# A change to a kernel

A Trainium2 kernel in Tile for eight cores. Each change is traced through the code before it is run; then its result is given, and at the end why.

## The inputs

From the reference program:

~~~python
kernel_name = 'mk_seq_postln_d1_jaxref_r4_a902ff'
_drawn_inputs = setup_float32
def setup_float32(seed: int=0):
    np.random.seed(seed)
    _w = jnp.asarray
    def _L0_attn_setup():
        import jax, jax.numpy as jnp
        import numpy as np
        DIM = 256
        N_HEADS = 16
        HEAD_DIM = DIM // N_HEADS
        SCALE = HEAD_DIM ** (-0.5)
        key = jax.random.key(0)
        k1, k2, k3 = jax.random.split(key, 3)
        x = jax.random.normal(k1, (4, 512, DIM), dtype=jnp.float32)
        w_qkv = jax.random.normal(k2, (DIM, 3 * DIM), dtype=jnp.float32) * DIM ** (-0.5)
        w_proj = jax.random.normal(k3, (DIM, DIM), dtype=jnp.float32) * DIM ** (-0.5)
        b_proj = jnp.zeros((DIM,), dtype=jnp.float32)
        return {'x': x, 'w_qkv': w_qkv, 'w_proj': w_proj, 'b_proj': b_proj}
    _L0_attn_in = _L0_attn_setup()
    def _L0_ffn_setup():
        import jax, jax.numpy as jnp
        import numpy as np
        B, C, D = (2, 512, 256)
        I = 512
        E, K = (8, 2)
        CF = 1.25
        key = jax.random.key(0)
        k1, k2, k3, k4 = jax.random.split(key, 4)
        scale = 0.02
        return {'hidden_states': jax.random.normal(k1, (B, C, D), jnp.float32), 'Wg': jax.random.normal(k2, (E, D), jnp.float32) * scale, 'W1': jax.random.normal(k3, (E, D, 2 * I), jnp.float32) * scale, 'W2': jax.random.normal(k4, (E, I, D), jnp.float32) * scale}
    _L0_ffn_in = _L0_ffn_setup()
    _d = {'L0_attn_x': _L0_attn_in['x'], 'L0_attn_w_qkv': _L0_attn_in['w_qkv'], 'L0_attn_w_proj': _L0_attn_in['w_proj'], 'L0_attn_b_proj': _L0_attn_in['b_proj'], 'L0_ffn_Wg': _L0_ffn_in['Wg'], 'L0_ffn_W1': _L0_ffn_in['W1'], 'L0_ffn_W2': _L0_ffn_in['W2']}
    _x0 = _d['L0_attn_x']
    _d['L0_attn_x'] = jax.random.normal(jax.random.fold_in(jax.random.key(0), 1), (32, 512, 256), dtype=_x0.dtype)
    del _x0
    return _d
def setup_float32(seed=0):
    import zlib
    import numpy as np
    out = dict(_drawn_inputs(seed))
    spreads = {'L0_attn_b_proj': (0.0, 0.1)}
    factors = {'L0_ffn_Wg': 3.652, 'L0_ffn_W1': 3.188, 'L0_ffn_W2': 3.181}
    for name, (base, spread) in spreads.items():
        noise = np.random.default_rng([zlib.crc32(name.encode()), seed]).standard_normal(out[name].shape)
        drawn = base * np.exp(spread * noise) if base else spread * noise
        out[name] = jnp.asarray(drawn.astype(out[name].dtype))
    for name, factor in factors.items():
        out[name] = (out[name] * factor).astype(out[name].dtype)
    return out
def setup_inputs():
    return {k: jnp.asarray(v).astype(jnp.bfloat16) for k, v in setup_float32(0).items()}
~~~

## The kernel

This version passes the check below. Parts that the changes do not touch are left out, as marked.

~~~python
from concourse import mybir, bass
from concourse.bass import IndirectOffsetOnAxis
from concourse.ap import dram_disjoint_views
from concourse.libnrt import PhysicalAddress
from concourse.replica_groups import get_dma_mask_from_physical, logical_to_physical_core_id
BF = mybir.dt.bfloat16
F32 = mybir.dt.float32
I32 = mybir.dt.int32
U32 = mybir.dt.uint32
AF = mybir.ActivationFunctionType
ALU = mybir.AluOpType
AX = mybir.AxisListType
ET = mybir.EngineType
EPS = 1e-5
# ... lines 15 to 29 stand in the diff
WHY = "the value is clamped or a count where it is made"
def input_shard_spec():
    return {"L0_attn_x": (("core_a", "core_b", "hbm"), None, None)}
def kernel(tc, ins, outs):
    nc = tc.nc
    x_d = ins["L0_attn_x"]
    wqkv_d = ins["L0_attn_w_qkv"]
    wp_d = ins["L0_attn_w_proj"]
    bp_d = ins["L0_attn_b_proj"]
    wg_d = ins["L0_ffn_Wg"]
# ... lines 40 to 44 left out
    cp = st.enter_context(tc.sbuf_pool(name="const", bufs=1))
    ps = st.enter_context(tc.tile_pool(name="ps", bufs=1, space=bass.MemoryType.PSUM))
    dr = st.enter_context(tc.tile_pool(name="dr", bufs=1, space=bass.MemoryType.DRAM))
    def pm(shape, dt=F32):
        return ps.tile(shape, dt, tag="m", bufs=3, name="m")
    V, G, S, P = nc.vector, nc.gpsimd, nc.scalar, nc.tensor
    def rsqrt(out_, var, n, pool):
        hv = pool.tile([128, n], F32, name="hv", bufs=2)
        V.tensor_scalar(hv[:], var, EPS, None, op0=ALU.add)
        sh = pool.tile([128, n], I32, name="sh", bufs=2)
        V.tensor_scalar(sh[:], hv[:].bitcast(I32), 1, None, op0=ALU.arith_shift_right)
        V.tensor_scalar(hv[:], hv[:], -0.5, None, op0=ALU.mult)
        y = pool.tile([128, n], F32, name="yn", bufs=2)
        V.tensor_scalar(y[:].bitcast(I32), sh[:], -1.0, 1597463007.0, op0=ALU.mult, op1=ALU.add)
        yield
        for i in range(3):
            t = pool.tile([128, n], F32, name="tn", bufs=2)
            V.tensor_tensor(t[:], y[:], y[:], op=ALU.mult)
# ... lines 63 to 68 stand in the diff
    load_x(0)
    wq_raw = cp.tile([128, 2, 768], BF, name="wq_raw")
    nc.scalar.dma_start(out=wq_raw[:], in_=wqkv_d.rearrange("(c p) f -> p c f", p=128))
    for b in range(1, NB):
        load_x(b)
    wp_pad = cp.tile([128, 4, 264], BF, name="wp_pad")
    G.memset(wp_pad[:], 0.0)
# ... lines 76 to 78 left out
    bias = cp.tile([128, 256], BF, name="bias")
    bT = cp.tile([128, 2], BF, name="bT")
    for j in range(4):
        for m in range(2):
            nc.scalar.dma_start(out=wp_pad[32 * j:32 * j + 16, 2 * m:2 * m + 2, 0:256], in_=wp_v[j // 2][j % 2][:, m])
# ... lines 84 to 93 stand in the diff
                        axis=AX.XY, op=ALU.add)
    v_aug = [cp.tile([128, 4, 16, 32], BF, name=f"v_aug{b}") for b in range(2)]
    for b in range(2):
        G.memset(v_aug[b][:], 1.0)
    upper = cp.tile([128, 128], BF, name="upper")
    G.memset(upper[:], 0.0)
    G.affine_select(out=upper[:], in_=upper[:], compare_op=ALU.is_ge, fill=1.0, base=0,
                    pattern=[[-1, 128]], channel_multiplier=1)
    ones = cp.tile([128, 128], BF, name="ones")
    V.memset(ones[:], 1.0)
    it = cp.tile([128, 8], I32, name="it")
    G.iota(it[:], pattern=[[-1, 8]], base=8, channel_multiplier=0)
# ... lines 106 to 108 left out
    V.tensor_scalar(i8[:], w8[:], -1.0, 8.0, op0=ALU.mult, op1=ALU.add)
    er = cp.tile([128, 8], F32, name="er")
# ... lines 111 to 119 stand in the diff
    tri = cp.tile([128, 8, 8], F32, name="tri")
    V.tensor_scalar(tri[:], itr[:], 0.0, None, op0=ALU.is_gt)
# ... lines 122 to 130 stand in the diff
    den = cp.tile([128, 8, 32], F32, name="den")
    oh = [cp.tile([128, NT, 8], F32, name=f"oh{k}") for k in range(2)]
    slot = cp.tile([128, NT, 8], F32, name="slot")
    tidx = cp.tile([128, NT, 8], U32, name="tidx")
    tval = cp.tile([128, NT, 8], F32, name="tval")
# ... lines 136 to 153 stand in the diff
        for c in range(2):
            t = pm([128, 8], BF)
            P.transpose(t[:], wg_raw[:, 128 * c:128 * c + 128], ident[0:8, 0:8])
            V.tensor_copy(wgT[:, c, :], t[:])
        yield 500
        for g in range(4):
            t = pm([128, 2, 128], BF)
            for c in range(2):
                P.transpose(t[:, c, :], wp_pad[:, g, 128 * c:128 * c + 128], ident[:])
# ... lines 163 to 170 left out
        t = pm([1, 8])
        for c in range(2):
            P.matmul(t[:], lhsT=bT[:, c:c + 1], rhs=wgT[:, c, :], start=c == 0, stop=c == 1)
        V.tensor_copy(brow[:], t[:])
        t = pm([128, 8])
        for c in range(2):
            P.matmul(t[:], lhsT=ones[:], rhs=wgT[:, c, :], start=c == 0, stop=c == 1)
        V.tensor_scalar(swg[:], t[:], -1.0, None, op0=ALU.mult)
# ... lines 179 to 185 stand in the diff
        for e, r in enumerate(rr):
            i = nc.sync.dma_start(out=xviews[u][e][bass.ds(r, 128), :], in_=zero[:])
            tc.declare_no_dep(i.ins, group=f"scatter{u}{tag}", reason="no assignment has a slot there")
    def weights():
        for e in range(8):
            for c in range(2):
                yield wall[:, e, 1024 * c:1024 * c + 1024], w1_d[e][128 * c:128 * c + 128, :]
            yield wall[:, e, 2048:3072].rearrange("p (c d) -> p c d", c=4), w2_d[e].rearrange("(c p) d -> p c d", p=128)
    weight_pieces = list(weights())
    def load_weights(n=1):
        for dst, src in [weight_pieces.pop(0) for _ in range(min(n, len(weight_pieces)))]:
            i = G.dma_start(out=dst, in_=src)
            if "qk" in T:
                tc.add_manual_dep(i.ins, T["qk"].ins.name, SYNC, reason="small transfers stay quick")
    T = {"guard": False}
    def few(n, g):
        return g if T["guard"] else n
    def prep_items(b):
        def xt():
            xT = ap.tile([128, 2, 512], BF, name="xT", bufs=few(3, 1))
            T["xT", b] = xT
            for c in range(2):
# ... lines 208 to 214 stand in the diff
            t = pm([128, 2, 256])
            for s in range(2):
                for c in range(2):
                    P.matmul(t[:, s, :], lhsT=xT[:, c, 128 * (k + s):128 * (k + s) + 128], rhs=wq_raw[:, c, 512:768],
# ... lines 219 to 221 left out
        def q(m):
# ... lines 223 to 225 left out
            for c in range(2):
                P.matmul(t[:], lhsT=wq_raw[:, c, 128 * m:128 * m + 128], rhs=T["xT", b][:, c, :], start=c == 0, stop=c == 1)
                yield 512
            V.tensor_copy(T["q", b][:, m, :], t[:])
        def k(m):
            if m == 0:
                T["k", b] = ap.tile([128, 8, 512], BF, name="k", bufs=2)
            t = pm([128, 512])
            for c in range(2):
# ... lines 235 to 243 stand in the diff
    queue = []
    dq = []
    late = []
    def need(*key):
        while not T.get(key):
            assert dq, key
            small()
    def small(n=1):
        while dq and n > 0:
            try:
                next(dq[0])
                n -= 1
            except StopIteration:
                dq.pop(0)
# ... lines 258 to 265 left out
    def run(*gens):
        for g in gens:
            for _ in g:
                pass
    def prep_guard(b):
        xT = T["xT", b]
# ... lines 272 to 309 left out
    def attention(b, plan, guard=False):
# ... lines 311 to 336 left out
        def normalise(b, g, aa, dd):
# ... lines 338 to 353 left out
            def scale():
# ... lines 355 to 376 left out
        def scores(g, kc, pr):
            if True:
                sc = ps.tile([128, 2, 512], F32, tag="sc", bufs=2, name="sc")
                for jj in range(2):
                    if guard:
                        rows, gq, gk = slice(32 * (2 * pr + jj), 32 * (2 * pr + jj) + 32), g, g
                    else:
                        rows, gq, gk = slice(64 * jj, 64 * jj + 64), g // 2, 2 * g + pr
# ... lines 385 to 389 left out
        for s, (g, kc) in enumerate(steps):
# ... lines 391 to 406 left out
            if plan.get("drain") == s:
# ... lines 408 to 415 left out
    def tail_items(b, tag=""):
        def residual():
            xb = ap.tile([128, 4, 256], F32, name="xb", bufs=1)
            G.tensor_tensor(xb[:], x_sb[b][:], bias[:].unsqueeze(1).to_broadcast([128, 4, 256]), op=ALU.add)
            T["xb", b] = xb
            yield 0
        def proj(k):
            n = 4 * b + k
            xT = T["xT", b]
            y = pm([128, 264])
            for g in range(4):
                P.matmul(y[:], lhsT=T["oT", b, g][:, 128 * k:128 * k + 128], rhs=wp_pad[:, g, :], start=g == 0, stop=False)
                yield 264
            P.matmul(y[:, 256:264], lhsT=ones[0:1, :], rhs=brow[:], start=False, stop=False)
            for c in range(2):
                P.matmul(y[:, 256:264], lhsT=xT[:, c, 128 * k:128 * k + 128], rhs=wgT[:, c, :], start=False, stop=c == 1)
            yield 100
            z = ap.tile([128, 256], F32, name="z1", bufs=4)
# ... lines 434 to 465 stand in the diff
        return a.unsqueeze(1).to_broadcast([128, n, 8])
    def t8(name, n=4):
        return rp.tile([128, n, 8], F32, name=name, bufs=1)
# ... lines 469 to 479 stand in the diff
        sel = rp.tile([128, 4, 8], BF, name="sel", bufs=1)
        V.tensor_tensor(sel[:], oh[0][:, sl, :], oh[1][:, sl, :], op=ALU.add)
        d = tn("d")
        V.tensor_tensor(d[:], tval[:, sl, 1], tval[:, sl, 0], op=ALU.subtract)
        yield
        yield
        pre = pm([128, 2, 4, 8])
        P.matmul(pre[:, 0].rearrange("p t e -> p (t e)"), lhsT=upper[:], rhs=sel[:].rearrange("p t e -> p (t e)"), start=True, stop=True)
        P.matmul(pre[:, 1].rearrange("p t e -> p (t e)"), lhsT=ones[:], rhs=sel[:].rearrange("p t e -> p (t e)"), start=True, stop=True)
# ... lines 489 to 510 left out
        for n in range(4):
            for k in range(2):
                i = G.indirect_dma_start(out=xs_d[u][:, :], out_offset=IndirectOffsetOnAxis(ap=slots[k][:, n:n + 1], axis=0),
                                         in_=x1[:, 4 * b + n, :], in_offset=None)
                key = f"scatter{u}{tag}"
                tc.declare_no_dep(i.ins, group=key, reason="every assignment has a slot of its own")
                tc.add_to_no_dep_group(key, i.ins)
        th = tn("th")
        S.activation(th[:], d[:], AF.Tanh, scale=-0.5)
        yield
        V.tensor_scalar(gt[0][:, sl], th[:], 0.5, 0.5, op0=ALU.mult, op1=ALU.add)
        V.tensor_scalar(gt[1][:, sl], th[:], -0.5, 0.5, op0=ALU.mult, op1=ALU.add)
# ... lines 523 to 661 stand in the diff
    ax = ExitStack()
    ap = ax.enter_context(tc.sbuf_pool(name="ap", bufs=1))
    pr = [prep_items(b) for b in range(NB)]
    rg = {}
    def names(b, *keys):
        return [pr[b][k] for k in keys]
    def front(*gens):
        return lambda: queue.__setitem__(slice(0, 0), list(gens))
    def plan(**kw):
        return {int(k[1:]) if k[0] == "w" else k: v for k, v in kw.items()}
    def settle(b):
# ... lines 673 to 679 stand in the diff
    settle(1)
    attention(1, plan(w0=prep_order(pr[2]), w5=[front(*tail_items(0))]))
# ... lines 682 to 688 stand in the diff
    bad = cp.tile([128, 1], BF, name="bad")
    def in_range():
        b1 = rp.tile([128, 2], F32, name="b1")
        dall = den[:].rearrange("p a f -> p (a f)")
        V.tensor_reduce(b1[:, 0:1], dall, axis=AX.X, op=ALU.max)
        V.tensor_reduce(b1[:, 1:2], dall, axis=AX.X, op=ALU.min)
        yield
        b2 = rp.tile([128, 2], F32, name="b2")
        V.tensor_scalar(b2[:, 0:1], b1[:, 0:1], DEN_HI, None, op0=ALU.is_gt)
        V.tensor_scalar(b2[:, 1:2], b1[:, 1:2], DEN_LO, None, op0=ALU.is_lt)
        V.tensor_tensor(bad[:], b2[:, 0:1], b2[:, 1:2], op=ALU.add)
        yield
        fp = pm([128, 1])
        P.matmul(fp[:], lhsT=ones[:], rhs=bad[:], start=True, stop=True)
        yield
        V.tensor_copy(ctot[:, 8:9], fp[:])
    call = mp.tile([128, 8, 9], F32, name="call")
# ... lines 706 to 712 stand in the diff
            cc.wait_inc(recv, inc, acquire=[call[:]])
        yield
# ... lines 715 to 718 left out
        lower = mp.tile([128, 8, 8], F32, name="lower")
        V.scalar_tensor_tensor(call[:, :, 0:8], er[:].unsqueeze(1).to_broadcast([128, 8, 8]), -2.0, call[:, :, 0:8],
                               op0=ALU.mult, op1=ALU.add)
        V.tensor_tensor(lower[:], call[:, :, 0:8].rearrange("p r e -> p e r"),
# ... lines 723 to 772 stand in the diff
            V.bn_aggr(mv2[:, i, :], bn[:])
            zs.append(z)
            yield
        rr2 = mp.tile([128, w], F32, name="rr2", bufs=2)
        if last:
            yield from rsqrt(rr2[:], mv2[:, :, 1], w, mp)
        else:
            V.tensor_scalar(rr2[:], mv2[:, :, 1], EPS, None, op0=ALU.add)
            G.tensor_tensor(rr2[:], rr2[:], negh[:, 0:w], op=ALU.pow)
            yield
            yield
        nm = mp.tile([128, w], F32, name="nm", bufs=2)
        V.scalar_tensor_tensor(nm[:], mv2[:, :, 0], -1.0, rr2[:], op0=ALU.mult, op1=ALU.mult)
# ... lines 786 to 799 stand in the diff
            to = PhysicalAddress.from_phys(phys[0], node_id=arm.node_id_4)
            masks = [0] + [get_dma_mask_from_physical(phys[i], phys[0]) for i in range(1, 8)]
            assert phys[r] == arm.pa.phys
            if r == 0:
                cc.wait_entry_barrier(synchronizes=[ev[:]])
            for t, w, sem in pieces:
                if r:
                    cc.remote_dma(ev[:, r, t - t0:t - t0 + w, :].rearrange("p t d -> p (t d)"),
# ... lines 808 to 836 stand in the diff
        need("combined", 0, 4 * q)
# ... lines 838 to 847 stand in the diff
            (recv,) = cc.sems
            inc = cc.remote_dma_broadcast_einops(ev[:], fin[:, 4 * q:4 * q + 4, :].rearrange("p t d -> p (t d)"),
                                                 remote_sem=recv, repeat="R p f -> S p R f")
            cc.wait_inc(recv, inc, acquire=[ev[:]])
# ... lines 852 to 867 stand in the diff
    gf = mp.tile([1, 1], F32, name="gf")
    V.tensor_reduce(gf[:], call[0:1, :, 8], axis=AX.X, op=ALU.add)
    fi = mp.tile([1, 1], I32, name="fi")
    V.tensor_copy(fi[:], gf[:])
    _, (flag,) = nc.values_load_multi_w_load_instructions(fi[:], min_val=0, max_val=1024, skip_runtime_bounds_check_because=WHY)
    with tc.If(flag > 0):
        T["guard"] = True
        with tc.sbuf_pool(name="apx", bufs=1) as ap:
            for b in range(NB):
                d = prep_items(b)
                run(d["x"], d["v0"], d["v2"])
                prep_guard(b)
# ... lines 880 to 902 stand in the diff
~~~

## The check

Each version is built for the chip and then run in the instruction-level simulator with its race detector on. The run must end, and the outputs must be finite and agree with the reference within bounds. A version can fail by a data race, a semaphore race, a deadlock, NaN or inf, wrong values, a read of memory that it has not written, or a refusal by the build. The simulator fills memory that was never written with NaN and refuses most reads of bytes that still belong to an earlier tile. Tile gives a tile its slot at its first write; tiles of one tag take their slots in the order in which the code first writes them, while other ready work may be reordered; a deadlock over slots is found when the kernel is built.

## Change 1, to the kernel above

~~~diff
--- before.py
+++ after.py
@@ -15,15 +15,20 @@
 NB = 4
 NT = 16
 NU = 2
-UB = NB // NU
-UT = NT // NU
-R = 512 * UB
+UOF = [0, 0, 0, 1]
+UB0 = [UOF.index(u) for u in range(NU)]
+UBL = [NB - 1 - UOF[::-1].index(u) for u in range(NU)]
+UT0 = [4 * b for b in UB0]
+UT = [4 * UOF.count(u) for u in range(NU)]
+R = 128 * max(UT)
 R1 = R + 128
-NJ = 2 * UT + 7
+NJ = [2 * n + 7 for n in UT]
+NJM = max(NJ)
+TRASH = 256 * max(UT)
+W = 260
 CAP = 5120
 DEN_LO = 1e-24
 DEN_HI = 1e33
-JA = 5
 HP = 400
 SYNC = mybir.DependencyInfo(mybir.DependencyClass.Sync, mybir.DependencyReason.DATA)
 NOSYNC = mybir.DependencyInfo(mybir.DependencyClass.NoSync, mybir.DependencyReason.DATA)
@@ -63,6 +68,10 @@
             V.tensor_tensor(t[:], t[:], hv[:], op=ALU.mult)
             V.scalar_tensor_tensor(y[:] if i < 2 else out_, t[:], 1.5, y[:], op0=ALU.add, op1=ALU.mult)
             yield
+    ident = cp.tile([128, 128], BF, name="ident")
+    G.memset(ident[:], 0.0)
+    G.affine_select(out=ident[:], in_=ident[:], compare_op=ALU.not_equal, fill=1.0, base=0,
+                    pattern=[[-1, 128]], channel_multiplier=1)
     x_sb = [cp.tile([128, 4, 256], BF, name=f"x_sb{b}") for b in range(NB)]
     def load_x(b):
         nc.sync.dma_start(out=x_sb[b][:], in_=x_d[b].rearrange("(t p) d -> p t d", p=128))
@@ -84,10 +93,6 @@
     nc.scalar.dma_start(out=wg_raw[:], in_=wg_d[:, :])
     nc.scalar.dma_start(out=bias[:], in_=bp_d[:].unsqueeze(0).to_broadcast([128, 256]))
     nc.scalar.dma_start(out=bT[:], in_=bp_d.rearrange("(c p) -> p c", p=128))
-    ident = cp.tile([128, 128], BF, name="ident")
-    G.memset(ident[:], 0.0)
-    G.affine_select(out=ident[:], in_=ident[:], compare_op=ALU.not_equal, fill=1.0, base=0,
-                    pattern=[[-1, 128]], channel_multiplier=1)
     hrow = cp.tile([128, 4], F32, name="hrow")
     for a in range(4):
         V.tensor_reduce(hrow[:, a:a + 1], ident[:].rearrange("p (j a r) -> p j a r", a=4, r=16)[:, :, a, :],
@@ -111,9 +116,9 @@
     V.tensor_scalar(er[:], i8[:], float(R1), None, op0=ALU.mult)
     negh = cp.tile([128, 4], F32, name="negh")
     V.memset(negh[:], -0.5)
-    itj = cp.tile([1, NJ], I32, name="itj")
-    G.iota(itj[:], pattern=[[1, NJ]], base=0, channel_multiplier=0)
-    jt = cp.tile([1, NJ], F32, name="jt")
+    itj = cp.tile([128, NJM], I32, name="itj")
+    G.iota(itj[:], pattern=[[1, NJM]], base=0, channel_multiplier=0)
+    jt = cp.tile([128, NJM], F32, name="jt")
     V.tensor_copy(jt[:], itj[:])
     itr = cp.tile([128, 8, 8], I32, name="itr")
     G.iota(itr[:], pattern=[[1, 8], [-1, 8]], base=0, channel_multiplier=0)
@@ -122,9 +127,15 @@
     reset = cp.tile([128, 8, 5], F32, name="reset")
     V.memset(reset[:], 1.0)
     V.memset(reset[:, :, 0:1], 0.0)
-    zero = cp.tile([128, 256], BF, name="zero")
+    zero = cp.tile([128, W], BF, name="zero")
     V.memset(zero[:], 0.0)
-    x1 = cp.tile([128, NT, 256], BF, name="x1")
+    V.memset(zero[:, 257:258], float(TRASH))
+    xf = cp.tile([128, NT, W // 2], F32, name="xf")
+    x1 = xf[:].bitcast(BF)
+    itt = cp.tile([128, NT], I32, name="itt")
+    for u in range(NU):
+        G.iota(itt[:, UT0[u]:UT0[u] + UT[u]], pattern=[[256, UT[u]]], base=0, channel_multiplier=2)
+    V.tensor_copy(xf[:, :, 128], itt[:])
     mv = cp.tile([128, NT, 2], F32, name="mv")
     rstd = cp.tile([128, NT], F32, name="rstd")
     lraw = cp.tile([128, NT, 8], F32, name="lraw")
@@ -136,18 +147,16 @@
     gt = [cp.tile([128, NT], F32, name=f"gt{k}") for k in range(2)]
     cum = [cp.tile([128, 8, 5], F32, name=f"cum{b}") for b in range(NB)]
     cnt = [c[:, :, 4] for c in cum]
-    tb = [cp.tile([128, 8], F32, name=f"tb{u}") for u in range(NU)]
-    wreg = [cp.tile([1, NJ], I32, name=f"wreg{u}") for u in range(NU)]
-    rreg = [cp.tile([1, NJ], I32, name=f"rreg{u}") for u in range(NU)]
-    hs = cp.tile([128, JA, 2, 512], BF, name="hs")
+    wreg = [cp.tile([1, NJ[u]], I32, name=f"wreg{u}") for u in range(NU)]
+    rreg = [cp.tile([1, NJ[u]], I32, name=f"rreg{u}") for u in range(NU)]
+    ej = [cp.tile([128, NJ[u]], F32, name=f"ej{u}") for u in range(NU)]
     wall = cp.tile([128, 8, 3072], BF, name="wall")
     wallf = wall[:].rearrange("p e f -> p (e f)")
-    xs_d = [dr.tile([8 * R1 + 128, 256], BF, name=f"xs_d{u}") for u in range(NU)]
-    ys_d = [dr.tile([NJ * 128, 256], BF, name=f"ys_d{u}") for u in range(NU)]
+    xs_d = [dr.tile([8 * R1 + 128, W], BF, name=f"xs_d{u}") for u in range(NU)]
+    yt_d = [dr.tile([TRASH + 2, 256], BF, name=f"yt_d{u}") for u in range(NU)]
     for u in range(NU):
         nc.sync.dma_start(out=xs_d[u][8 * R1:, :], in_=zero[:])
     xviews = [dram_disjoint_views(xs_d[u], 8) for u in range(NU)]
-    yviews = [dram_disjoint_views(ys_d[u], NJ) for u in range(NU)]
     wgT = cp.tile([128, 2, 8], BF, name="wgT")
     swg = cp.tile([128, 8], F32, name="swg")
     def setup_proj():
@@ -179,7 +188,7 @@
         yield 200
     def clear_xs(u, tag):
         er_ = rp.tile([1, 8], I32, name="crow", bufs=1)
-        V.tensor_copy(er_[:], cnt[u * UB + UB - 1][0:1])
+        V.tensor_copy(er_[:], cnt[UBL[u]][0:1])
         yield
         rr = nc.values_load_multi_w_load_instructions(er_[:], engines=[ET.SP], min_val=0, max_val=8 * R1 - 128,
                                                       skip_runtime_bounds_check_because=WHY)[1]
@@ -208,7 +217,7 @@
                 t = pm([128, 512], BF)
                 for k in range(4):
                     P.transpose(t[:, 128 * k:128 * k + 128], x_sb[b][:, k, 128 * c:128 * c + 128], ident[:])
-                V.tensor_copy(xT[:, c, :], t[:])
+                (S.copy if b == 0 and c else V.tensor_copy)(xT[:, c, :], t[:])
                 yield 512
         def v(k):
             xT = T["xT", b]
@@ -235,9 +244,9 @@
                 P.matmul(t[:], lhsT=wq_raw[:, c, 256 + 128 * m:384 + 128 * m], rhs=T["xT", b][:, c, :], start=c == 0, stop=c == 1)
                 yield 512
             kf = ap.tile([128, 512], BF, name="kf", bufs=few(2, 1))
-            V.tensor_copy(kf[:], t[:])
+            (S.copy if b == 0 and m == 0 else V.tensor_copy)(kf[:], t[:])
             for a in range(4):
-                V.tensor_scalar(T["k", b][:, 4 * m + a, :], kf[:], hrow[:, a:a + 1], None, op0=ALU.mult)
+                (G if a > 1 and b else V).tensor_scalar(T["k", b][:, 4 * m + a, :], kf[:], hrow[:, a:a + 1], None, op0=ALU.mult)
         return dict(x=xt(), q0=q(0), k0=k(0), v0=v(0), v2=v(2), q1=q(1), k1=k(1))
     def prep_order(d):
         return [d[k] for k in ("x", "q0", "k0", "v0", "v2", "q1", "k1")]
@@ -434,32 +443,42 @@
             T["z1", n] = z
             V.tensor_tensor(z[:], y[:, 0:256], T["xb", b][:, k, :], op=ALU.add)
             V.tensor_copy(lraw[:, n, :], y[:, 256:264])
-            bn = ap.tile([128, 6], F32, name="bn", bufs=4)
-            V.bn_stats(bn[:], z[:])
-            V.bn_aggr(mv[:, n, :], bn[:])
-            V.scalar_tensor_tensor(lraw[:, n, :], swg[:], mv[:, n, 0:1], lraw[:, n, :], op0=ALU.mult, op1=ALU.add)
-            V.max(tval[:, n, :], lraw[:, n, :])
-            V.max_index(tidx[:, n, :], tval[:, n, :], lraw[:, n, :])
             if k == 3:
                 dq.append(post(b, tag))
         return [residual()] + [proj(k) for k in range(4)]
     def post(b, tag):
         sl = slice(4 * b, 4 * b + 4)
+        bn = rp.tile([128, 4, 6], F32, name="bn", bufs=2)
+        for k in range(4):
+            V.bn_stats(bn[:, k, :], T["z1", 4 * b + k][:])
+            if k % 2:
+                yield
+        for k in range(4):
+            V.bn_aggr(mv[:, 4 * b + k, :], bn[:, k, :])
         ve = rp.tile([128, 4], F32, name="ve", bufs=2)
         V.tensor_scalar(ve[:], mv[:, sl, 1], EPS, None, op0=ALU.add)
         G.tensor_tensor(rstd[:, sl], ve[:], negh[:], op=ALU.pow)
+        yield
+        for n in range(4 * b, 4 * b + 4):
+            V.scalar_tensor_tensor(lraw[:, n, :], swg[:], mv[:, n, 0:1], lraw[:, n, :], op0=ALU.mult, op1=ALU.add)
+        yield
+        for n in range(4 * b, 4 * b + 4):
+            V.max(tval[:, n, :], lraw[:, n, :])
+        for n in range(4 * b, 4 * b + 4):
+            V.max_index(tidx[:, n, :], tval[:, n, :], lraw[:, n, :])
+        yield
         r = route(b, tag)
         for _ in range(2):
             next(r)
             yield
         for n in range(4 * b, 4 * b + 4):
-            (V if b == NB - 1 else G).tensor_scalar(x1[:, n, :], T["z1", n][:], mv[:, n, 0:1], rstd[:, n:n + 1],
+            (V if b == NB - 1 else G).tensor_scalar(x1[:, n, 0:256], T["z1", n][:], mv[:, n, 0:1], rstd[:, n:n + 1],
                                                     op0=ALU.subtract, op1=ALU.mult)
             if n % 2:
                 yield
         yield from r
-        if b % UB == UB - 1:
-            yield from table(b // UB, tag)
+        if b == UBL[UOF[b]]:
+            yield from table(UOF[b], tag)
     def bc(a, n=4):
         return a.unsqueeze(2).to_broadcast([128, n, 8])
     def bce(a, n=4):
@@ -469,11 +488,12 @@
     def tn(name, n=4):
         return rp.tile([128, n], F32, name=name, bufs=1)
     def route(b, tag):
-        u, sl = b // UB, slice(4 * b, 4 * b + 4)
-        first = b % UB == 0
+        u, sl = UOF[b], slice(4 * b, 4 * b + 4)
+        first = b == UB0[u]
         V.tensor_copy(cum[b][:, :, 0], er[:] if first else cnt[b - 1])
         idx = rp.tile([128, 4, 2], F32, name="idx", bufs=1)
         V.tensor_copy(idx[:], tidx[:, sl, 0:2])
+        V.tensor_copy(xf[:, sl, 129], tidx[:, sl, 0])
         for k in range(2):
             V.tensor_tensor(oh[k][:, sl, :], bce(i8[:]), bc(idx[:, :, k]), op=ALU.is_equal)
         yield
@@ -523,139 +543,111 @@
     def table(u, tag=""):
         yield from clear_xs(u, tag)
         ti = rp.tile([128, 8], I32, name="ti", bufs=1)
-        V.scalar_tensor_tensor(ti[:], cnt[u * UB + UB - 1], 127.0, er[:], op0=ALU.add, op1=ALU.subtract)
+        V.scalar_tensor_tensor(ti[:], cnt[UBL[u]], 127.0, er[:], op0=ALU.add, op1=ALU.subtract)
         V.tensor_scalar(ti[:], ti[:], 7, None, op0=ALU.arith_shift_right)
         tf = rp.tile([128, 8], F32, name="tf", bufs=1)
         V.tensor_copy(tf[:], ti[:])
         tcum = rp.tile([128, 8], F32, name="tcum", bufs=1)
         V.tensor_tensor_scan(tcum[:], ones[:, 0:8], tf[:], 0.0, op0=ALU.mult, op1=ALU.add)
         yield
-        ge = rp.tile([1, NJ, 8], F32, name="ge", bufs=1)
-        V.tensor_tensor(ge[:], tcum[0:1, :].unsqueeze(1).to_broadcast([1, NJ, 8]),
-                        jt[:].unsqueeze(2).to_broadcast([1, NJ, 8]), op=ALU.is_le)
-        ef = rp.tile([1, NJ], F32, name="ef", bufs=1)
-        V.tensor_reduce(ef[:], ge[:], axis=AX.X, op=ALU.add)
-        yield
-        V.tensor_scalar(ef[:], ef[:], 7.0, None, op0=ALU.min)
-        V.tensor_scalar(wreg[u][:], ef[:], 3072.0, None, op0=ALU.mult)
-        V.scalar_tensor_tensor(ef[:], ge[:, :, 7], 1000.0, ef[:], op0=ALU.mult, op1=ALU.add)
-        V.tensor_tensor(ge[:], ge[:], tf[0:1, :].unsqueeze(1).to_broadcast([1, NJ, 8]), op=ALU.mult)
-        yield
-        bf = rp.tile([1, NJ], F32, name="bf", bufs=1)
-        V.tensor_reduce(bf[:], ge[:], axis=AX.X, op=ALU.add)
-        V.tensor_tensor(bf[:], jt[:], bf[:], op=ALU.subtract)
-        V.tensor_scalar(bf[:], bf[:], 128.0, None, op0=ALU.mult)
-        yield
-        V.scalar_tensor_tensor(bf[:], ef[:], float(R1), bf[:], op0=ALU.mult, op1=ALU.add)
-        V.tensor_scalar(rreg[u][:], bf[:], 8.0 * R1, None, op0=ALU.min)
-        V.tensor_tensor(tb[u][:], tcum[:], tf[:], op=ALU.subtract)
-        V.scalar_tensor_tensor(tb[u][:], tb[u][:], 128.0, er[:], op0=ALU.mult, op1=ALU.subtract)
+        n = NJ[u]
+        ge = rp.tile([128, NJM, 8], F32, name="ge", bufs=1)[:, 0:n, :]
+        V.tensor_tensor(ge, tcum[:].unsqueeze(1).to_broadcast([128, n, 8]),
+                        jt[:, 0:n].unsqueeze(2).to_broadcast([128, n, 8]), op=ALU.is_le)
+        ef = rp.tile([1, NJM], F32, name="ef", bufs=1)[:, 0:n]
+        V.tensor_reduce(ej[u][:], ge, axis=AX.X, op=ALU.add)
+        yield
+        V.tensor_scalar(ej[u][:], ej[u][:], 7.0, None, op0=ALU.min)
+        V.tensor_scalar(wreg[u][:], ej[u][0:1, :], 3072.0, None, op0=ALU.mult)
+        V.scalar_tensor_tensor(ef, ge[0:1, :, 7], 1000.0, ej[u][0:1, :], op0=ALU.mult, op1=ALU.add)
+        V.tensor_tensor(ge[0:1], ge[0:1], tf[0:1, :].unsqueeze(1).to_broadcast([1, n, 8]), op=ALU.mult)
+        yield
+        bf = rp.tile([1, NJM], F32, name="bf", bufs=1)[:, 0:n]
+        V.tensor_reduce(bf, ge[0:1], axis=AX.X, op=ALU.add)
+        V.tensor_tensor(bf, jt[0:1, 0:n], bf, op=ALU.subtract)
+        V.tensor_scalar(bf, bf, 128.0, None, op0=ALU.mult)
+        yield
+        V.scalar_tensor_tensor(bf, ef, float(R1), bf, op0=ALU.mult, op1=ALU.add)
+        V.tensor_scalar(rreg[u][:], bf, 8.0 * R1, None, op0=ALU.min)
         T["table", u] = True
         yield
-    def regs(t, j0, eng, hi):
-        n = min(8, NJ - j0)
+    def regs(t, j0, n, eng, hi):
         return nc.values_load_multi_w_load_instructions(t[0:1, j0:j0 + n], engines=[eng], min_val=0, max_val=hi,
                                                         skip_runtime_bounds_check_because=WHY)[1]
-    def moe_regs(u, what):
+    def moe_regs(u):
         pe, sp = [], []
-        for j0 in range(0, NJ, 8):
-            pe.extend(regs(wreg[u], j0, ET.PE, 7 * 3072))
-            if what == "all":
-                sp.extend(regs(rreg[u], j0, ET.SP, 8 * R1))
+        for j0 in range(0, NJ[u], 8):
+            n = min(8, NJ[u] - j0)
+            pe.extend(regs(wreg[u], j0, n, ET.PE, 7 * 3072))
+            sp.extend(regs(rreg[u], j0, n, ET.SP, 8 * R1))
         return pe, sp
     def moe0(u, j, rg):
-        xg = rp.tile([128, 256], BF, name="xg", bufs=8)
-        nc.sync.dma_start(out=xg[:], in_=xs_d[u][bass.ds(rg[1][j], 128), :])
+        xg = rp.tile([128, W // 2], F32, name="xg", bufs=8)
+        nc.sync.dma_start(out=xg[:].bitcast(BF), in_=xs_d[u][bass.ds(rg[1][j], 128), :])
         T["xg", u, j] = xg
-    def moe1a(u, j, E=None):
-        xg = T["xg", u, j]
+    def moe1a(u, j):
+        xg = T.pop(("xg", u, j))
+        xb = xg[:].bitcast(BF)
         t = pm([128, 2, 128], BF)
         for c in range(2):
-            P.transpose(t[:, c, :], xg[:, 128 * c:128 * c + 128], ident[:])
+            P.transpose(t[:, c, :], xb[:, 128 * c:128 * c + 128], ident[:])
         xgT = rp.tile([128, 2, 128], BF, name="xgT", bufs=4)
-        (E or V.tensor_copy)(xgT[:], t[:])
+        S.copy(xgT[:], t[:])
         T["xgT", u, j] = xgT
-        T.pop(("xg", u, j))
-    def moe1b(u, j, rg, direct):
+        di = rp.tile([128, 1], U32, name="di", bufs=8)
+        V.scalar_tensor_tensor(di[:], xg[:, 129:130], ej[u][:, j:j + 1], xg[:, 128:129], op0=ALU.not_equal, op1=ALU.add)
+        T["di", u, j] = di
+    def moe1b(u, j, rg):
         pe, xgT = rg[0], T["xgT", u, j]
-        if direct:
-            h = ps.tile([128, 2, 512], F32, tag="sc", bufs=2, name="h")
-            hh = [h[:, 0, :], h[:, 1, :]]
-        else:
-            hh = [pm([128, 512])[:] for i in range(2)]
+        h = ps.tile([128, 2, 512], F32, tag="sc", bufs=2, name="h")
         for i in range(2):
-            for c in range(2):
-                P.matmul(hh[i], lhsT=xgT[:, c, :], rhs=wallf[:, bass.ds(pe[j] + (c * 1024 + i * 512), 512)],
-                         start=c == 0, stop=c == 1)
-                yield 512
-        if direct:
-            gl = rp.tile([128, 512], BF, name="gl", bufs=2)
-            S.activation(gl[:], hh[0], AF.Gelu)
-            hm = rp.tile([128, 512], BF, name="hm", bufs=3)
-            V.tensor_tensor(hm[:], gl[:], hh[1], op=ALU.mult)
-            T["hm", u, j] = hm[:]
-        else:
-            for i in range(2):
-                V.tensor_copy(hs[:, j, i, :], hh[i])
-            T["hm", u, j] = hs[:, j, 0, :]
-    def moe2a(u, j):
-        t = pm([128, 4, 128], BF)
-        for c in range(4):
-            P.transpose(t[:, c, :], T["hm", u, j][:, 128 * c:128 * c + 128], ident[:])
-        hT = rp.tile([128, 4, 128], BF, name="hT", bufs=3)
-        S.copy(hT[:], t[:])
-        T["hT", u, j] = hT
+            for f in range(4):
+                for c in range(2):
+                    P.matmul(h[:, i, 128 * f:128 * f + 128], rhs=xgT[:, c, :],
+                             lhsT=wallf[:, bass.ds(pe[j] + (c * 1024 + i * 512 + f * 128), 128)], start=c == 0, stop=c == 1)
+        gl = rp.tile([128, 512], BF, name="gl", bufs=2)
+        S.activation(gl[:], h[:, 0, :], AF.Gelu)
+        hm = rp.tile([128, 512], BF, name="hm", bufs=4)
+        V.tensor_tensor(hm[:], gl[:], h[:, 1, :], op=ALU.mult)
+        T["hm", u, j] = hm
     def moe2b(u, j, rg):
-        pe, hT = rg[0], T["hT", u, j]
+        pe, hm = rg[0], T["hm", u, j]
         y = pm([128, 256])
         for c in range(4):
-            P.matmul(y[:], lhsT=hT[:, c, :], rhs=wallf[:, bass.ds(pe[j] + (2048 + c * 256), 256)], start=c == 0, stop=c == 3)
-        ysb = rp.tile([128, 256], BF, name="ysb", bufs=4)
+            P.matmul(y[:], lhsT=hm[:, 128 * c:128 * c + 128], rhs=wallf[:, bass.ds(pe[j] + (2048 + c * 256), 256)],
+                     start=c == 0, stop=c == 3)
+        ysb = rp.tile([128, 256], BF, name="ysb", bufs=6)
         S.copy(ysb[:], y[:])
-        nc.sync.dma_start(out=yviews[u][j][128 * j:128 * j + 128, :], in_=ysb[:])
-    def early(u, rg, n):
-        for j in range(n):
-            moe0(u, j, rg())
-        yield 1 << 20
-        yield 1 << 20
-        moe1a(u, 0)
-        yield 256
-        for j in range(n):
-            if j + 1 < n:
-                moe1a(u, j + 1)
-                yield 256
-            yield from moe1b(u, j, rg(), False)
-    def pipeline(work, rg, at={}, rate=2):
-        full = [w for w in work if not w[2]]
+        i = G.indirect_dma_start(out=yt_d[u][:, :], out_offset=IndirectOffsetOnAxis(ap=T["di", u, j][:], axis=0),
+                                 in_=ysb[:], in_offset=None)
+        key = f"result{u}{T['guard']}"
+        tc.declare_no_dep(i.ins, group=key, reason="every assignment has a row of its own; the spare rows are not read")
+        tc.add_to_no_dep_group(key, i.ins)
+    def pipeline(work, rg, at={}):
         done = [0, 0]
         def ahead(k, n):
-            while done[k] < min(n, len(full)):
-                u, j, _ = full[done[k]]
+            while done[k] < min(n, len(work)):
+                u, j = work[done[k]]
                 if u not in rg:
                     break
                 if k == 1:
-                    moe1a(u, j, S.copy)
+                    moe1a(u, j)
                 elif ("xg", u, j) not in T:
                     moe0(u, j, rg[u])
                 done[k] += 1
-        ahead(0, 4)
+        ahead(0, 5)
         ahead(1, 2)
-        seen = 0
         for i in range(len(work) + 2):
             for f in at.get(i, []):
                 f()
-            if i < len(work) and not work[i][2]:
-                seen += 1
-                ahead(0, seen + 4)
-                ahead(1, seen + 1)
-                run(moe1b(work[i][0], work[i][1], rg[work[i][0]], True))
-            small(1)
-            if 1 <= i <= len(work):
-                moe2a(*work[i - 1][:2])
+            if i < len(work):
+                ahead(0, i + 6)
+                ahead(1, i + 2)
+                moe1b(*work[i], rg[work[i][0]])
             small(1)
             if i >= 2:
-                u, j, _ = work[i - 2]
-                moe2b(u, j, rg[u])
+                moe2b(*work[i - 2], rg[work[i - 2][0]])
+            small(1)
     rp = st.enter_context(tc.sbuf_pool(name="rp", bufs=1))
     man = st.enter_context(tc.manual_schedule(engines={ET.PE, ET.SP, ET.DVE, ET.Activation, ET.Pool}))
     mp = st.enter_context(tc.sbuf_pool(name="mp", bufs=1))
@@ -673,7 +665,7 @@
         run(*prep_order(pr[b]))
     def rg0():
         need("table", 0)
-        rg[0] = moe_regs(0, "all")
+        rg[0] = moe_regs(0)
     run(*names(0, "x", "q0", "k0"))
     attention(0, plan(w0=names(0, "v0", "v2"), drain=0, w1=names(0, "q1", "k1"), w3=[setup_proj()],
                       w6=list(prep_order(pr[1]))))
@@ -682,7 +674,7 @@
     settle(2)
     attention(2, plan(w0=prep_order(pr[3]), w5=[front(*tail_items(1))]))
     settle(3)
-    attention(3, plan(w3=[rg0, early(0, lambda: rg[0], JA)], w5=[front(*tail_items(2))], w14=[lambda: [moe0(0, j, rg[0]) for j in range(JA, JA + 4)]]))
+    attention(3, plan(w5=[front(*tail_items(2))], w15=[rg0, lambda: [moe0(0, j, rg[0]) for j in range(5)]]))
     def all_late():
         while late:
             late.pop(0)[1]()
@@ -706,7 +698,7 @@
     ctot = mp.tile([128, 9], F32, name="ctot")
     prev = mp.tile([128, NU, 8], F32, name="prev")
     def exchange():
-        V.tensor_tensor(ctot[:, 0:8], cnt[UB - 1], cnt[NB - 1], op=ALU.add)
+        V.tensor_tensor(ctot[:, 0:8], cnt[UBL[0]], cnt[UBL[1]], op=ALU.add)
         with tc.collective(replica_groups=[list(range(8))], shared_outs=[call[:]], sems=1) as cc:
             (recv,) = cc.sems
             inc = cc.remote_dma_broadcast_einops(call[:], ctot[:], remote_sem=recv, repeat="R p f -> S p R f")
@@ -723,50 +715,35 @@
                         tri[:, bass.ds(pid, 1), :].to_broadcast([128, 8, 8]), op=ALU.mult)
         V.tensor_reduce(prev[:, 0, :], lower[:], axis=AX.X, op=ALU.add)
         V.tensor_tensor(prev[:, 0, :], prev[:, 0, :], er[:], op=ALU.subtract)
-        V.tensor_tensor(prev[:, 1, :], prev[:, 0, :], cnt[UB - 1], op=ALU.add)
+        V.tensor_tensor(prev[:, 1, :], prev[:, 0, :], cnt[UBL[0]], op=ALU.add)
         V.tensor_tensor(prev[:, 1, :], prev[:, 1, :], er[:], op=ALU.subtract)
         yield
-    gsl = {(u, k): mp.tile([128, UT], U32, name=f"gs{u}{k}") for u in range(NU) for k in range(2)}
-    def gather_slots(u):
-        sl = slice(UT * u, UT * u + UT)
-        yrow = mp.tile([128, UT, 8], F32, name="yrow", bufs=1)
-        V.tensor_tensor(yrow[:], slot[:, sl, :], bce(tb[u][:], UT), op=ALU.add)
+    def gates(u):
+        sl = slice(UT0[u], UT0[u] + UT[u])
+        kp = mp.tile([128, max(UT), 8], F32, name="kp", bufs=1)[:, 0:UT[u], :]
+        V.tensor_tensor(kp, slot[:, sl, :], bce(prev[:, u, :], UT[u]), op=ALU.add)
+        V.tensor_scalar(kp, kp, float(CAP), None, op0=ALU.is_lt)
         for k in range(2):
-            w = mp.tile([128, UT, 8], F32, name="gw", bufs=2)
-            V.tensor_tensor(w[:], yrow[:], oh[k][:, sl, :], op=ALU.mult)
-            sf = mp.tile([128, UT], F32, name="gsf", bufs=2)
-            V.tensor_reduce(sf[:], w[:], axis=AX.X, op=ALU.add)
-            V.tensor_copy(gsl[u, k][:], sf[:])
-            yield
-    def gates(u):
-        sl = slice(UT * u, UT * u + UT)
-        kp = mp.tile([128, UT, 8], F32, name="kp", bufs=1)
-        V.tensor_tensor(kp[:], slot[:, sl, :], bce(prev[:, u, :], UT), op=ALU.add)
-        V.tensor_scalar(kp[:], kp[:], float(CAP), None, op0=ALU.is_lt)
-        for k in range(2):
-            w = mp.tile([128, UT, 8], F32, name="gw", bufs=2)
-            V.tensor_tensor(w[:], kp[:], oh[k][:, sl, :], op=ALU.mult)
-            sf = mp.tile([128, UT], F32, name="gsf", bufs=2)
-            V.tensor_reduce(sf[:], w[:], axis=AX.X, op=ALU.add)
-            V.tensor_tensor(gt[k][:, sl], gt[k][:, sl], sf[:], op=ALU.mult)
+            w = mp.tile([128, max(UT), 8], F32, name="gw", bufs=1)[:, 0:UT[u], :]
+            V.tensor_tensor(w, kp, oh[k][:, sl, :], op=ALU.mult)
+            sf = mp.tile([128, max(UT)], F32, name="gsf", bufs=2)[:, 0:UT[u]]
+            V.tensor_reduce(sf, w, axis=AX.X, op=ALU.add)
+            V.tensor_tensor(gt[k][:, sl], gt[k][:, sl], sf, op=ALU.mult)
             yield
     fin = mp.tile([128, NT, 256], BF, name="fin")
-    def gather(u, n0):
-        r = []
-        for k in range(2):
-            rk = mp.tile([128, 256], BF, name=f"r{k}", bufs=8)
-            G.indirect_dma_start(out=rk[:], out_offset=None, in_=ys_d[u][:, :],
-                                 in_offset=IndirectOffsetOnAxis(ap=gsl[u, k][:, n0:n0 + 1], axis=0))
-            r.append(rk)
-        T["r", u, n0] = r
+    def gather(u, n0, w):
+        r = mp.tile([128, 4, 2, 256], BF, name="r", bufs=3)
+        nc.sync.dma_start(out=r[:, 0:w], in_=yt_d[u][256 * n0:256 * (n0 + w), :].rearrange("(n p k) d -> p n k d", p=128, k=2))
+        for i in range(w):
+            T["r", u, n0 + i] = r[:, i]
     def combine(u, n0, w=4, last=True):
         zs, mv2 = [], mp.tile([128, w, 2], F32, name="mv2", bufs=2)
         for i in range(w):
-            n = UT * u + n0 + i
+            n = UT0[u] + n0 + i
             r = T["r", u, n0 + i]
             z = mp.tile([128, 256], F32, name="z", bufs=6)
-            V.scalar_tensor_tensor(z[:], r[0][:], gt[0][:, n:n + 1], x1[:, n, :], op0=ALU.mult, op1=ALU.add)
-            V.scalar_tensor_tensor(z[:], r[1][:], gt[1][:, n:n + 1], z[:], op0=ALU.mult, op1=ALU.add)
+            V.scalar_tensor_tensor(z[:], r[:, 0], gt[0][:, n:n + 1], x1[:, n, 0:256], op0=ALU.mult, op1=ALU.add)
+            V.scalar_tensor_tensor(z[:], r[:, 1], gt[1][:, n:n + 1], z[:], op0=ALU.mult, op1=ALU.add)
             yield
             bn = mp.tile([128, 6], F32, name="bn2", bufs=4)
             V.bn_stats(bn[:], z[:])
@@ -786,14 +763,14 @@
         yield
         for i in range(w):
             if last and i % 2:
-                V.tensor_scalar(fin[:, UT * u + n0 + i, :], zs[i][:], mv2[:, i, 0:1], rr2[:, i:i + 1], op0=ALU.subtract, op1=ALU.mult)
+                V.tensor_scalar(fin[:, UT0[u] + n0 + i, :], zs[i][:], mv2[:, i, 0:1], rr2[:, i:i + 1], op0=ALU.subtract, op1=ALU.mult)
             else:
-                S.activation(fin[:, UT * u + n0 + i, :], zs[i][:], AF.Identity, scale=rr2[:, i:i + 1], bias=nm[:, i:i + 1])
+                S.activation(fin[:, UT0[u] + n0 + i, :], zs[i][:], AF.Identity, scale=rr2[:, i:i + 1], bias=nm[:, i:i + 1])
         T["combined", u, n0] = True
         yield
     def ship(cc, ev, pieces, eng, dma):
         t0 = pieces[0][0]
-        outv = [out[4 * r:4 * r + 4].rearrange("b (t p) d -> p (b t) d", p=128) for r in range(8)]
+        outv = out.rearrange("(r b) (t p) d -> p (b t) r d", b=4, p=128)
         for arm in tc.SwitchCoreId(eng, n=256):
             r, base = arm.logical % 8, arm.logical - arm.logical % 8
             phys = [logical_to_physical_core_id(base + i, arm.node_id_4) for i in range(8)]
@@ -808,29 +785,22 @@
                                   fin[:, t:t + w, :].rearrange("p t d -> p (t d)"), remote_sem=sem,
                                   pid=to.pnc, routing_id=to.rid, dma_engine_mask=masks[r])
                 else:
-                    dma(out=outv[0][:, t:t + w, :], in_=fin[:, t:t + w, :])
+                    dma(out=outv[:, t:t + w, 0, :], in_=fin[:, t:t + w, :])
                     cc.wait_inc(sem, sum(bin(m).count("1") for m in masks), acquire=[ev[:, :, t - t0:t - t0 + w, :]])
-                    for i in range(1, 8):
-                        dma(out=outv[i][:, t:t + w, :], in_=ev[:, i, t - t0:t - t0 + w, :])
+                    for i in range(w):
+                        dma(out=outv[:, t + i, 1:8, :], in_=ev[:, 1:8, t - t0 + i, :])
     def rg1():
         need("table", 1)
-        rg[1] = moe_regs(1, "all")
+        rg[1] = moe_regs(1)
     def later():
         yield from in_range()
         yield from exchange()
         for u in range(NU):
-            yield from gather_slots(u)
             yield from gates(u)
         T["gates",] = True
-    def gelu_mults():
-        for j in range(JA):
-            V.tensor_tensor(hs[:, j, 0, :], hs[:, j, 0, :], hs[:, j, 1, :], op=ALU.mult)
-            yield
-        T["hs",] = True
     def tail3():
         need("oT", 3, 3)
         run(*tail_items(3))
-        dq.append(gelu_mults())
         dq.append(later())
     ex = ExitStack()
     def ship_first(q):
@@ -838,10 +808,10 @@
         if q == 0:
             ax.close()
             ep = ex.enter_context(tc.sbuf_pool(name="ep", bufs=1))
-            T["ev"] = [ep.tile([128, 8, 4, 256], BF, name=f"ev{i}") for i in range(2)]
+            T["ev"] = [ep.tile([128, 8, 4, 256], BF, name=f"ev{i}") for i in range(UT[0] // 4)]
         ev = T["ev"][q]
         with tc.collective(replica_groups=[list(range(8))], shared_outs=[ev[:]], sems=1, stream=f"first{q}") as cc:
-            ship(cc, ev, [(4 * q, 4, cc.sems[0])], [ET.Pool], nc.gpsimd.dma_start)
+            ship(cc, ev, [(4 * q, 4, cc.sems[0])], [ET.Pool, ET.SP], nc.sync.dma_start)
     def ship_again(q):
         ev = ey.tile([128, 8, 1024], BF, name="ev", bufs=2)
         with tc.collective(replica_groups=[list(range(8))], shared_outs=[ev[:]], sems=1) as cc:
@@ -852,16 +822,18 @@
         for r in range(8):
             nc.sync.dma_start(out=out[4 * r + q].rearrange("(t p) d -> p t d", p=128),
                               in_=ev[:, r, :].rearrange("p (t d) -> p t d", t=4))
-    def first_half():
+    def first_part(n0):
         need("gates")
-        for n in range(UT):
-            gather(0, n)
+        gather(0, n0, 4)
+        dq.append(combine(0, n0, last=False))
     drain()
     all_late()
-    S.activation(hs[:, :, 0, :], hs[:, :, 0, :], AF.Gelu)
-    work = [(0, j, False) for j in range(JA, NJ)] + [(0, j, True) for j in range(JA)] + [(1, j, False) for j in range(NJ)]
-    at = {3: [tail3], NJ - 6: [rg1], NJ - JA: [lambda: need("hs")],
-          NJ + 4: [first_half], NJ + 6: [lambda: dq.extend([combine(0, 0, last=False), combine(0, 4, last=False)])], NJ + 15: [lambda: ship_first(0)], NJ + 20: [lambda: ship_first(1)]}
+    work = [(u, j) for u in range(NU) for j in range(NJ[u])]
+    n = NJ[0]
+    at = {3: [tail3], n - 7: [rg1]}
+    for q in range(3):
+        at.setdefault(n + 3 + 4 * q, []).append(lambda q=q: first_part(4 * q))
+        at.setdefault(n + 7 + 4 * q, []).append(lambda q=q: ship_first(q))
     pipeline(work, rg, at)
     small(1 << 20)
     ex.close()
@@ -880,23 +852,23 @@
                 attention(b, {}, True)
                 run(*tail_items(b, "x"))
                 small(1 << 20)
-        rgx = {u: moe_regs(u, "all") for u in range(NU)}
-        pipeline([(u, j, False) for u in range(NU) for j in range(NJ)], rgx)
+        rgx = {u: moe_regs(u) for u in range(NU)}
+        pipeline(work, rgx)
         run(exchange())
         for u in range(NU):
-            run(gather_slots(u), gates(u))
-        for n in range(UT):
-            gather(0, n)
-            if n % 4 == 3:
-                run(combine(0, n - 3))
+            run(gates(u))
+        for n in range(0, UT[0], 4):
+            gather(0, n, 4)
+            run(combine(0, n))
         with tc.sbuf_pool(name="ey", bufs=1) as ey:
-            for q in range(UB):
+            for q in range(3):
                 ship_again(q)
     ez = st.enter_context(tc.sbuf_pool(name="ez", bufs=1))
-    ev = ez.tile([128, 8, UT, 256], BF, name="ev")
-    for n in range(UT):
-        gather(1, n)
-    run(combine(1, 0), combine(1, 4))
-    with tc.collective(replica_groups=[list(range(8))], shared_outs=[ev[:]], sems=4, stream="second") as cc:
-        ship(cc, ev, [(UT + 2 * i, 2, cc.sems[i]) for i in range(4)], [ET.Pool, ET.SP], nc.sync.dma_start)
+    ev = ez.tile([128, 8, 4, 256], BF, name="ev")
+    for n in range(0, UT[1], 2):
+        gather(1, n, 2)
+    for n in range(0, UT[1], 2):
+        run(combine(1, n, 2))
+    with tc.collective(replica_groups=[list(range(8))], shared_outs=[ev[:]], sems=UT[1], stream="second") as cc:
+        ship(cc, ev, [(UT0[1] + i, 1, cc.sems[i]) for i in range(UT[1])], [ET.Pool, ET.SP], nc.sync.dma_start)
     st.close()
~~~

### Trace

1. Hunks in order.
   - Constants: `UOF=[0,0,0,1]`, lists `UB0, UBL, UT0, UT, NJ`, plus `TRASH` and `W=260`. `ident` moves up.
   - `itj`/`jt` go to 128 partitions. `zero` is widened. `x1` becomes a BF view of `xf`. `hs`, `tb` and `ys_d` go; `ej` and `yt_d` come.
   - Some copies move to S, some k products to G.
   - LayerNorm statistics and top-k move from `proj` into `post`. `route` writes `xf[:, sl, 129]`; `table` makes `ej`.
   - MoE: `di`, a transposed first matmul, an indirect scatter of results, no `moe2a`, no early half.
   - `gather` becomes a plain DMA (tag `r`, bufs 3). `ship` uses another view of `out`. `ship_first` runs three times on Pool and SP. The guard path and the end follow suit.

2. Constants by hand. `UB0=[0,3]`. The reversed list is `[1,0,0,0]`, so `UBL=[2,3]`. `UT=[12,4]`, `UT0=[0,12]`, R=1536, R1=1664, `NJ=[31,15]`, TRASH=3072. A token picks an expert at most once, so an expert gets at most 1536 rows. The zero block starts at most at 7·1664+1536 = 8·R1−128, which is the `max_val` of `clear_xs`. Registers per engine: 31+15=46, against 2·23=46 before.

3. Does the row tag survive the bitcast? `xf` is [128,16,130] F32, 260 BF elements a row. Word 128 is elements 256 and 257. `V.memset(zero[:, 257:258], float(TRASH))` sets the high half; 3072=1.5·2^11 is exact in bf16, so the word reads 3072.0. Token words come from `itt`: `base=0`, 256 per tile, 2 per partition, hence 2·token. For u=1 the base restarts at 0, as `yt_d[1]` needs. All columns of `x1[:, 4*b+n, :]` are written before the scatter: 0:256 in `post`, word 128 at setup, word 129 in `route` before its first yield. Low halves of these small even integers hold only a few leading bits, so no NaN pattern arises even when read as BF. Closed.

4. Destination index: `(xg[129] != ej[j]) + xg[128]`. `ej` counts experts with `tcum <= j`, the expert of tile j, equal on all partitions because `cnt` comes from the all-ones matmul. The first choice gets 2·token, the second 2·token+1. Zero rows give 3072 or 3073, and `yt_d` has `TRASH + 2` rows. In bounds. The in1, pointer scalar and U32 output are VectorE operands in SBUF starting at partition 0; legal.

5. Table for tile 30 when unused: `ge[...,7]=1`, so `ef` is at least 1000, times 1664, clamped to 8·R1, the preset zero rows. `ej` is clamped to 7. Partial tiles read fewer than 128 rows past the count, all zeroed by `clear_xs`. No unwritten row is read.

6. First matmul. `lhsT=wallf[..., 128]`, `rhs=xgT[:, c, :]` give out[f, token]. The slice ends at most at 1024+512+384+128=2048, within the expert's W1 part. Four groups share one bank, each with `start=c == 0`: does one clear another? Each group finishes both c before the next starts; the Trainium skill's PSUM page says the flag clears bits and leaves data, so finished blocks stay. `hm[:, 128*c:...]` is then W2's stationary chunk with f on partitions, matching `(c p) d -> p c d`. The transposes are rightly gone. A register-held offset now sits on the stationary operand; the Trainium skill does not forbid it, but no printed line shows it working before.

7. Pipeline, `work` of 46. Five `xg` are preloaded at step 15. i=0: loads up to 6, `moe1a` for 0 and 1. At i=24 `rg1` runs; index 31 is first wanted at i=26. `hm` lives j to j−2, three of 4. `di` lives i+1 to i−2, four of 8. `xg` lives about four of 8. In i=46 and 47, of the MoE stages only `moe2b` runs. The last u=0 `moe2b` is at i=32, and `first_part(0)` at 34. Ships come at 38, 42, 46, all inside the 48 trips; at 38 `ship_first(0)` precedes `first_part(4)`. `need("combined",0,0)` finds its generator in `dq`. Closed.

8. Result scatter. Several partial tiles write rows 3072 and 3073 from different indirect DMAs, and one DMA names them repeatedly. Is that a race? The DMA page says duplicate destinations keep one writer's data and that DMAs on one queue are unordered, so those bytes really are unordered. `gather` reads only rows up to 256·12, so the value is harmless. The accesses are declared with `declare_no_dep` and `add_to_no_dep_group`. The earlier scatter used the same declaration over truly distinct slots, so whether the detector honours it for real overlap is not settled by the printed lines. This stays open.

9. Is every row of `yt_d` read also written? Every token has two distinct experts, so both rows exist. The read lies outside the group and keeps its dependence on the writes. "(n p k) d" with p=128, k=2 yields row 256n+2p+k. `r` has three slots for three gathers; the last two gathers reuse slots whose combines are done.

10. `post` now reads `z1` for statistics, with more yields. Could `proj` of the next batch want a slot first? `x1` already read `z1` in `post`. Batch 1's old `post` also carried `table`, about seven yields, now gone, but those came after the `x1` reads, while the about five added come before them. Batch 2's is forced by `need("table", 0)`, before `tail3`. That `need` asserts on a non-empty `dq`; how the queue paces step 15 is left out, but ten steps follow the front insertion at step 5.

11. Shipping. `(r b) (t p) d -> p (b t) r d`: b stride is 512 rows, four t of 128 rows, so b and t merge. Slices [128,w,256] and [128,7,256] match. Core 0's SP waits for the other cores, whose sends depend on their own combines and on the ready signal, not on later SP work of core 0. The final ship already used Pool and SP with `nc.sync.dma_start`. Final sems 4 for four one-tile pieces: matched.

12. Space. `hs` frees 10240 bytes; `r` adds 4096 and `hm`/`ysb` about 2 KiB; `hT` frees 3 KiB. `ev` grows 32 to 48 KiB in the room `ap` left; the total cannot be formed. `ez` shrinks to 16 KiB.

13. G takes a>1 of the k products: SBUF operands only, legal. S copies from PSUM into BF, legal. Guard: `xg` keys were popped, so loads are reissued; the group key carries `T['guard']`.

14. Forecast: indices, accumulation, slots and shapes close. The riskiest new access is the indirect write to the spare rows, covered by the declared group and never read back; a race report there is the chief alternative. Next comes a build refusal over the dynamic stationary operand or space. A pass is the more likely result.

Verdict before the run: it passes the check (chance of passing: 68 in 100).

### Result

The version failed with a data race.

~~~text
concourse.bass_interp.WorkerRaceCondition: Worker process crashed during simulation: 2 (exit code 1), 3 (exit code 1), 4 (exit code 1), 6 (exit code 1), 7 (exit code 1), 8 (exit code 1)
Worker 2 raised bass_rust.RaceCondition: Single-core race (core 1)
WRITE(yt_d0_203) without proper synchronization with prior op WRITE(yt_d0_203) that updates DMASW2_88 to 144, but this WRITE only waited on DMASW2_88 >= 128. Both are SDMA packets (numbered per (queue, engine) ring, over the whole run, in the order their producers registered them): prior is packets on SWDGE queue 0 (qPoolDynamic) engines 8,9,10,11,12,13,14,15 (#66 on engine 0); current is packets on SWDGE queue 0 (qPoolDynamic) engines 7,8,9,10,11,12,13,14,15 (#70 on engine 0): the two DMAs spray these bytes over their engines differently (or the simulator does not know which engine moves whic [cut]
Prior Instruction I-2886 :  PL DMACopy wait:S[Activation_88]>=172 out=[dt.bfloat16@yt_d0_203_set:[[256, 3074], [1, 256]]] in=[dt.bfloat16@ysb_2882_set:[[256, 128], [1, 256]], dt.uint32@di_2651_set:[[1, 128], [1, 1]], R[Pool_last_index_2884]] queue=qPoolDynamic mode=Copy oob_is_err=True cce_op=AluOpType.bypass single_packet=False ant_dge_precooked=False  update:S[DMASW2_88]+=16 layer=timed_kernel
Current Instruction I-3068 :  PL DMACopy wait:S[Activation_88]>=184 out=[dt.bfloat16@yt_d0_203_set:[[256, 3074], [1, 256]]] in=[dt.bfloat16@ysb_3064_set:[[256, 128], [1, 256]], dt.uint32@di_2898_set:[[1, 128], [1, 1]], R[Pool_last_index_3066]] queue=qPoolDynamic mode=Copy oob_is_err=True cce_op=AluOpType.bypass single_packet=False ant_dge_precooked=False  update:S[DMASW6_88]+=16 layer=timed_kernel
~~~

## Trying a fix

Step 8 left this open: `I-2886` and `I-3068` both write `yt_d0` rows 3072 or 3073, and the `declare_no_dep` group supplies no order. The cut message's `DMASW2_88` 144 against 128 shows it missing. Each padding row needs its own destination, within one scatter too.

~~~diff
--- before.py
+++ after.py
@@ -121,4 +121,8 @@
     jt = cp.tile([128, NJM], F32, name="jt")
     V.tensor_copy(jt[:], itj[:])
+    its = cp.tile([128, NJM], I32, name="its")
+    G.iota(its[:], pattern=[[256, NJM]], base=0, channel_multiplier=2)
+    spare = cp.tile([128, NJM], F32, name="spare")
+    V.tensor_copy(spare[:], its[:])
     itr = cp.tile([128, 8, 8], I32, name="itr")
     G.iota(itr[:], pattern=[[1, 8], [-1, 8]], base=0, channel_multiplier=0)
@@ -154,5 +158,5 @@
     wallf = wall[:].rearrange("p e f -> p (e f)")
     xs_d = [dr.tile([8 * R1 + 128, W], BF, name=f"xs_d{u}") for u in range(NU)]
-    yt_d = [dr.tile([TRASH + 2, 256], BF, name=f"yt_d{u}") for u in range(NU)]
+    yt_d = [dr.tile([TRASH + 256 * NJ[u], 256], BF, name=f"yt_d{u}") for u in range(NU)]
     for u in range(NU):
         nc.sync.dma_start(out=xs_d[u][8 * R1:, :], in_=zero[:])
@@ -596,5 +600,8 @@
         T["xgT", u, j] = xgT
         di = rp.tile([128, 1], U32, name="di", bufs=8)
-        V.scalar_tensor_tensor(di[:], xg[:, 129:130], ej[u][:, j:j + 1], xg[:, 128:129], op0=ALU.not_equal, op1=ALU.add)
+        dp = rp.tile([128, 1], F32, name="dp", bufs=2)
+        V.scalar_tensor_tensor(dp[:], xg[:, 128:129], float(TRASH), spare[:, j:j + 1], op0=ALU.is_ge, op1=ALU.mult)
+        V.tensor_tensor(dp[:], dp[:], xg[:, 128:129], op=ALU.add)
+        V.scalar_tensor_tensor(di[:], xg[:, 129:130], ej[u][:, j:j + 1], dp[:], op0=ALU.not_equal, op1=ALU.add)
         T["di", u, j] = di
     def moe1b(u, j, rg):
~~~

Padding at partition p of tile j goes to 3072 + 256j + 2p, plus 0 or 1, so no two assignments or padding rows share a destination. The largest index for `u=0` is 11007 in 11008 rows. Token tags stop at 3070 and stay unchanged. The new tiles take a few hundred bytes per partition, an unknown margin. A later fault in gathering or shipping may have been hidden; a pass is still likelier. Chance of passing: 74 in 100.

The patched version passed the check.

The pass confirms that separate spare rows remove the reported race; the patched version was not run on a chip. The patch cures the overlap, with no order added. "`yt_d0` rows 3072 or 3073" is too wide: two tiles can meet only on 3073. The run does not show that "within one scatter too" was needed. It costs 7934 more rows in `yt_d0` and two more Vector instructions per tile.

## Why change 1 failed

`declare_no_dep` takes away Tile's ordering and puts none in its place, while the detector still compares the rows written. The message shows the missing wait, and the pass of the patched version, whose scatters stand in the same group, shows that distinct rows are not reported.

`di` sends padding of expert 0 to row 3072, and only that expert's one partial tile pads. Padding of experts 1 to 7, and every unused tile (`ej` clamped to 7), goes to row 3073, so 3073 is the only row of `yt_d0` that two tiles share. Before the change each tile wrote its own 128 rows through `yviews`, which protected the results.

On a chip nothing is harmed by this: `gather` reads only rows below 3072 for u=0, and the DMA page lets one writer of a repeated row win. Only the checker objects. Not run on a chip.

The trace in hindsight. Step 8 reached the place and then left it: "whether the detector honours it for real overlap is not settled", after which step 14 took the declared group as cover and called a pass likelier. The printed code already gave two DMAs an equal destination row and no wait. The earlier group held only disjoint slots, so its passing said nothing about overlap.

Step 8 also misplaced the clash. Steps 4 and 5 had what places it on one row: `ej` clamped to 7 and a zero tag 0.

Step 7's "`moe1a` for 0 and 1" at i=0 is off: `ahead(1, 2)` does both before the loop. Step 10's "about seven yields" of the old `table` are six, the one in `clear_xs` included, which still exceeds the five added.

To carry over. When scatters are put in a `declare_no_dep` group, compute the destination rows of padding and unused tiles too: a row that two DMAs of the group write, with no other wait to order the writes, is reported as a race even if nothing ever reads it.
